# A change to a kernel

A Trainium2 kernel in raw Bass. Each change is traced through the code before it is run; then its result is given, and at the end why.

## The inputs

From the reference program:

~~~python
kernel_name = 'mk_macaron_d1_jaxref_r8_b293f8'
~~~

The reference program's inputs, by name, type and shape:

~~~text
L0_attn_x: float32 [2, 2048, 128]
L0_attn_rope_cos: float32 [508, 4]
L0_attn_rope_sin: float32 [508, 4]
L0_attn_wq: float32 [128, 128]
L0_attn_wk: float32 [128, 128]
L0_attn_wv: float32 [128, 128]
L0_attn_wo: float32 [128, 128]
L0_attn_q_norm_w: float32 [8]
L0_attn_k_norm_w: float32 [8]
L0_ffn_gate_w: float32 [8, 128]
L0_ffn_w_gate: float32 [8, 128, 176]
L0_ffn_w_up: float32 [8, 128, 176]
L0_ffn_w_down: float32 [8, 176, 128]
L0_ffn_sw_gate: float32 [128, 176]
L0_ffn_sw_up: float32 [128, 176]
L0_ffn_sw_down: float32 [176, 128]
L0_ffn_shared_gate_w: float32 [1, 128]
~~~

## The kernel

This version passes the check below. Parts that the changes do not touch are left out, as marked.

~~~python
from contextlib import ExitStack
import concourse.bass as bass
from concourse import mybir
F32 = mybir.dt.float32
F32R = mybir.dt.float32r
BF16 = mybir.dt.bfloat16
ALU = mybir.AluOpType
ACT = mybir.ActivationFunctionType
AX = mybir.AxisListType
P = 128
D = 128
BATCH, SEQ = 2, 2048
T = BATCH * SEQ
NT = T // P
BLK = 512
NB = T // BLK
TPB = BLK // P
BPS = SEQ // BLK
# ... lines 19 to 21 left out
CH = -(-R // P)
HEADS, HD = 16, 8
HD1 = HD + 1
BH = BATCH * HEADS
PATCH = 508
KT = SEQ // P
LN_EPS, RMS_EPS = 1e-5, 1e-6
BUFS = 3
# ... lines 30 to 33 left out
MR = 3
# ... lines 35 to 40 left out
def build(nc, x_in, rope_cos, rope_sin, wq, wk, wv, wo, q_norm_w, k_norm_w, gate_w, w_gate, w_up,
# ... lines 42 to 50 left out
    with ExitStack() as ctx:
# ... lines 52 to 55 left out
        ps = ctx.enter_context(nc.psum_tensor("ps", [P, 8, BLK], F32))
# ... lines 57 to 65 left out
        block_rows = sb("block_rows", [P, NB, P])
# ... lines 67 to 82 left out
        with ExitStack() as weights_ctx:
            raw_w = [weights_ctx.enter_context(nc.sbuf_tensor("raw_" + w, [P, CH * P], F32))
                     for w in ("wgate", "wup", "wdown")]
            load_phase(nc, sem, sb, locals())
            norm_phase(nc, sem, "n1", ps, x, stats, xnT, ident, gateT, logits,
                       split=list(zip(raw_w, (wgate, wup, wdown))))
# ... lines 89 to 92 left out
        qkv_phase(nc, sem, ps, xnT, (wqT, wkT, wvT), norm_w, head_mean, block_rows, swap, rope,
# ... lines 94 to 96 left out
        output_phase(nc, sem, ps, x, stats, woT, block_rows, o_rows, den_rows)
# ... lines 98 to 101 left out
def load_phase(nc, sem, sb, g):
    ps, ident, raw_w = g["ps"], g["ident"], g["raw_w"]
# ... lines 104 to 109 left out
    turned = sem("ld_turned")
    copied = sem("ld_copied")
    lows = sem("ld_lows")
    with ExitStack() as tmp:
# ... lines 114 to 126 left out
        def _(sp):
# ... lines 128 to 138 left out
            for i, t in enumerate(("rope_cos", "rope_sin")):
                head = P - first_turned
                sp.dma_start(raw_rope[first_turned:P, i, 0, :], g[t][0:head, :]).then_inc(consts, 16)
                sp.dma_start(raw_rope[:, i, 1:TPB, :],
# ... lines 143 to 146 left out
        def _(pool):
# ... lines 148 to 159 left out
            pool.dma_start(g["block_rows"][:], g["c_block_rows"]).then_inc(loaded, 16)
# ... lines 161 to 164 left out
        def _(act):
# ... lines 166 to 170 left out
            for i, w in enumerate(("wgate", "wup", "wdown")):
                act.wait_ge(w_loaded[i], 16 * (2 if i < 2 else 3))
                hi = g[w][HI][:] if i < 2 else g[w][HI][:].rearrange("p c d -> p (c d)")
                act.activation(hi, raw_w[i][:], ACT.Copy).then_inc(rounded, 1)
        @block.tensor
        def _(pe):
            pe.wait_ge(consts, 16 * 16)
            for i in range(4):
                pe.transpose(ps[:, i, 0:D], raw[:, i, :], ident[:]).then_inc(turned, 1)
            pe.transpose(ps[:, 4, 0:E + 1], raw_gate[:], ident[0:E + 1, 0:E + 1]).then_inc(turned, 1)
            pe.matmul(ps[:, 5, 0:2], dim_rows[:], raw_nw[:], start=True, stop=True).then_inc(turned, 1)
            for i in range(2):
                for n in range(TPB):
                    last = pe.transpose(ps[0:HD // 2, 6 + i, n * P:(n + 1) * P], raw_rope[:, i, n, :], ident[:])
                last.then_inc(turned, 1)
            pe.wait_ge(lows, 4)
            for i in range(2):
                pe.wait_ge(copied, 7 + i)
                pe.matmul(ps[:, i, :], pair_rows[:, i, :], ropeT[:, i, :], start=True, stop=True).then_inc(turned, 1)
        @block.vector
        def _(dve):
# ... lines 192 to 204 left out
            dve.wait_ge(turned, 6)
            small = [(g[w], ps[:, i, 0:D]) for i, w in enumerate(("wqT", "wkT", "wvT"))]
            small.append((g["gateT"], ps[:, 4, 0:E + 1]))
            for parts, made in small:
                dve.tensor_copy(parts[HI][:, 0:made.shape[-1]], made).then_inc(copied, 1)
            dve.tensor_copy(g["woT"][:], ps[:, 3, 0:D]).then_inc(copied, 1)
            dve.tensor_scalar(g["norm_w"][:, 0:1], ps[:, 5, 0:1], float(HD) ** -0.5, None, ALU.mult).then_inc(copied, 1)
            for i in range(2):
                dve.wait_ge(turned, 7 + i)
                dve.tensor_copy(ropeT[:, i, :], ps[0:HD // 2, 6 + i, :]).then_inc(copied, 1)
            dve.wait_ge(copied, 4)
            for parts, made in small:
                n = made.shape[-1]
                dve.tensor_tensor(parts[LO][:, 0:n], made, parts[HI][:, 0:n].bitcast(F32), ALU.subtract).then_inc(lows, 1)
# ... lines 219 to 221 left out
            for i in range(2):
                dve.wait_ge(turned, 9 + i)
# ... lines 224 to 228 left out
def norm_phase(nc, sem, tag, ps, x, stats, xnT, ident, gateT=None, logits=None,
               split=()):
    step = sem(tag + "_step")
    rooted = sem(tag + "_rooted")
    normed = sem(tag + "_normed")
    turned = sem(tag + "_turned")
# ... lines 235 to 240 left out
    TURNED, SCORED, BACK, BANKS = 0, 3, 5, 3
    NE = E + 1
    with ExitStack() as tmp:
# ... lines 244 to 248 left out
        mean = tb("mean", [P, NT])
        between = tb("between", [P, NT])
        spread = tb("spread", [P, NT])
        var = tb("var", [P, NT])
        std = tb("std", [P, NT])
        rstd = tb("rstd", [P, NT])
        xn = tb("xn", [P, 2, TPB, D])
# ... lines 256 to 258 left out
        def _(dve):
            even, odd = stats[:, :, 0:3], stats[:, :, 3:6]
            dve.tensor_tensor(total[:], even[:, :, 1], odd[:, :, 1], ALU.add).then_inc(step, 1)
            dve.tensor_tensor(diff[:], even[:, :, 1], odd[:, :, 1], ALU.subtract).then_inc(step, 1)
            dve.tensor_tensor(within[:], even[:, :, 2], odd[:, :, 2], ALU.add).then_inc(step, 1)
            dve.wait_ge(step, 3)
            dve.scalar_tensor_tensor(between[:], diff[:], 0.25, diff[:], ALU.mult, ALU.mult).then_inc(step, 1)
            dve.tensor_scalar(spread[:], within[:], 1.0 / D, LN_EPS, ALU.mult, ALU.add).then_inc(step, 1)
            dve.tensor_scalar(mean[:], total[:], 0.5, None, ALU.mult).then_inc(step, 1)
            dve.wait_ge(step, 6)
            dve.tensor_tensor(var[:], between[:], spread[:], ALU.add).then_inc(step, 1)
            dve.wait_ge(rooted, 1)
            dve.reciprocal(rstd[:], std[:]).then_inc(step, 1)
            dve.wait_ge(step, 8)
            def low(b):
                dve.wait_ge(rounded, b + 1)
                cols = slice(b * BLK, (b + 1) * BLK)
                dve.tensor_tensor(xnT[LO][:, cols], ps[:, TURNED + b % BANKS, :], xnT[HI][:, cols].bitcast(F32),
                                  ALU.subtract).then_inc(rest, 1)
            for b in range(NB):
                if b >= 2:
                    dve.wait_ge(turned, b - 1)
                for j in range(TPB):
                    n = b * TPB + j
                    last = dve.tensor_scalar(xn[:, b % 2, j, :], x[:, n, :], mean[:, n:n + 1], rstd[:, n:n + 1],
                                             ALU.subtract, ALU.mult)
                last.then_inc(normed, 1)
                if b >= 1:
                    low(b - 1)
            low(NB - 1)
        @block.tensor
        def _(pe):
# ... lines 291 to 298 left out
            def turn_back(b):
# ... lines 300 to 302 left out
                for j in range(TPB):
                    last = pe.transpose(ps[:, BACK + b % 2, j * NE:(j + 1) * NE], scoresT[:, b % 2, j * P:(j + 1) * P],
                                        ident[0:NE, 0:NE])
                last.then_inc(back, 1)
            for b in range(NB + 4):
                if b < NB:
                    pe.wait_ge(normed, b + 1)
                    if b >= BANKS:
                        pe.wait_ge(rest, b - BANKS + 1)
                    for j in range(TPB):
                        last = pe.transpose(ps[:, TURNED + b % BANKS, j * P:(j + 1) * P], xn[:, b % 2, j, :], ident[:])
                    last.then_inc(turned, 1)
                if gateT is not None and 2 <= b < NB + 2:
# ... lines 316 to 319 left out
        def _(act):
            act.wait_ge(step, 7)
            act.activation(std[:], var[:], ACT.Sqrt).then_inc(rooted, 1)
            for b in range(NB + 4):
                if b < NB:
                    act.wait_ge(turned, b + 1)
                    act.activation(xnT[HI][:, b * BLK:(b + 1) * BLK], ps[:, TURNED + b % BANKS, :], ACT.Copy).then_inc(rounded, 1)
                if gateT is not None and 2 <= b < NB + 2:
# ... lines 328 to 331 left out
                    act.activation(scoresT[:, n % 2, :], ps[0:NE, SCORED + n % 2, :], ACT.Copy).then_inc(scored_kept, 1)
                if gateT is not None and b >= 4:
                    n = b - 4
                    act.wait_ge(back, n + 1)
                    act.activation(logits[:, n * TPB:(n + 1) * TPB, :],
                                   ps[:, BACK + n % 2, 0:TPB * NE].rearrange("p (n e) -> p n e", e=NE),
                                   ACT.Copy).then_inc(kept, 1)
        if split:
            @block.gpsimd
            def _(pool):
                for raw, parts in split:
                    hi, lo = (a[:] if len(a.shape) == 2 else a[:].rearrange("p c d -> p (c d)") for a in parts)
                    pool.tensor_tensor(lo, raw[:], hi.bitcast(F32), ALU.subtract)
def routing_phase(nc, sem, tag, ps, logits, rank, identb, combT):
    step = sem(tag + "_step")
    shifted = sem(tag + "_shifted")
    exped = sem(tag + "_exped")
    split = sem(tag + "_split")
    turned = sem(tag + "_turned")
    kept = sem(tag + "_kept")
    NE = E + 1
    with ExitStack() as tmp:
# ... lines 354 to 365 left out
        parts = tb("parts", [P, NT, 3, NE], BF16)
# ... lines 367 to 370 left out
        def _(dve):
            count = [0]
            def then(ins):
                count[0] += 1
                ins.then_inc(step, 1)
                dve.wait_ge(step, count[0])
            lg = logits[:, :, 0:E]
            then(dve.tensor_reduce(top[:, 0, :], lg, AX.X, ALU.max))
            dve.tensor_tensor(ex[:], lg, wide(top[:, 0, :]), ALU.subtract).then_inc(shifted, 1)
            dve.wait_ge(exped, 2)
            then(dve.tensor_reduce(top[:, 1, :], ex[:], AX.X, ALU.add))
            then(dve.reciprocal(top[:, 2, :], top[:, 1, :]))
            then(dve.tensor_tensor(prob[:], ex[:], wide(top[:, 2, :]), ALU.mult))
            then(dve.tensor_reduce(top[:, 0, :], prob[:], AX.X, ALU.max))
            then(dve.tensor_tensor(key[:], prob[:], wide(top[:, 0, :]), ALU.is_equal))
            then(dve.tensor_tensor(key[:], key[:], rank[:].unsqueeze(1).broadcast_to([P, NT, E]), ALU.mult))
            then(dve.tensor_reduce(top[:, 3, :], key[:], AX.X, ALU.max))
            then(dve.tensor_tensor(first[:], key[:], wide(top[:, 3, :]), ALU.is_equal))
            then(dve.scalar_tensor_tensor(rest[:], first[:], -2.0, prob[:], ALU.mult, ALU.add))
            then(dve.tensor_reduce(top[:, 1, :], rest[:], AX.X, ALU.max))
            then(dve.tensor_tensor(key[:], rest[:], wide(top[:, 1, :]), ALU.is_equal))
            then(dve.tensor_tensor(key[:], key[:], rank[:].unsqueeze(1).broadcast_to([P, NT, E]), ALU.mult))
            then(dve.tensor_reduce(top[:, 3, :], key[:], AX.X, ALU.max))
# ... lines 394 to 401 left out
            then(dve.tensor_copy(parts[:, :, 0, :], comb[:]))
            then(dve.tensor_tensor(resid[:], comb[:], parts[:, :, 0, :], ALU.subtract))
            then(dve.tensor_copy(parts[:, :, 1, :], resid[:]))
            dve.tensor_tensor(parts[:, :, 2, :], resid[:], parts[:, :, 1, :], ALU.subtract).then_inc(split, 1)
        @block.scalar
        def _(act):
# ... lines 408 to 410 left out
            for b in range(NB):
                act.wait_ge(turned, b + 1)
                act.activation(combT[:, b * BLK:(b + 1) * BLK],
                               ps[0:3 * NE, b % 2, :].bitcast(BF16)[:, 0:BLK], ACT.Copy).then_inc(kept, 1)
        @block.tensor
        def _(pe):
            pe.wait_ge(split, 1)
            for b in range(NB):
                if b >= 2:
                    pe.wait_ge(kept, b - 1)
                for j in range(TPB):
                    last = pe.transpose(ps[0:3 * NE, b % 2, :].bitcast(BF16)[:, j * P:(j + 1) * P],
                                        parts[:, b * TPB + j, :, :].rearrange("p a e -> p (a e)"), identb[:])
                last.then_inc(turned, 1)
def expert_phase(nc, sem, tag, ps, x, xnT, wgate, wup, wdown, expert_rows, combT, ident, stats=None,
# ... lines 426 to 428 left out
    spread = sem(tag + "_spread")
# ... lines 430 to 436 left out
    turned = sem(tag + "_turned")
    added = sem(tag + "_added")
    stored = sem(tag + "_stored")
# ... lines 440 to 444 left out
    with ExitStack() as tmp:
# ... lines 446 to 454 left out
        def over_blocks(eng, first, turn):
            first()
            with eng.Fori(0, NB // 2 - 1) as it:
                for par in range(2):
                    turn(it * 2 + par, par, False)
            turn(NB - 2, 0, False)
            turn(NB - 1, 1, True)
        @block.tensor
        def _(pe):
            def up(blk, par, c):
                n, i, cols = blk * CH + c, (par + c) % 2, slice(c * P, (c + 1) * P)
# ... lines 466 to 468 left out
                for bank, w, done in ((GATE, wgate, gated), (UP, wup, upped)):
# ... lines 470 to 472 left out
                    last.then_inc(done, 1)
                pe.matmul(ps[:, SPREAD + i, :], expert_rows[:, cols], combT[:, tokens],
                          start=True, stop=True).then_inc(spread, 1)
            def down(blk, par, c):
# ... lines 477 to 479 left out
                at = slot[par * CH + c]
                for m, (wp, hp) in enumerate(PASSES):
                    last = pe.matmul(ps[:, Y, :], wdown[wp][0:rows[c], c, :], hidden[hp][0:rows[c], at, :],
# ... lines 483 to 489 left out
            def turn(blk, par, last):
                for c in range(3, CH + 3):
                    if c < CH:
                        up(blk, par, c)
                    elif not last:
                        up(blk + 1, 1 - par, c - CH)
                    if c - 2 < CH:
                        down(blk, par, c - 2)
                    elif not last:
                        down(blk + 1, 1 - par, c - 2 - CH)
                pe.wait_ge(summed_kept, blk + 1 + PRIME)
                pe.wait_ge(added, blk + PRIME)
                for j in range(TPB):
                    tr = pe.transpose(ps[:, YT, j * P:(j + 1) * P], yT[:, j * P:(j + 1) * P], ident[:])
                tr.then_inc(turned, 1)
            over_blocks(pe, first, turn)
        @block.scalar
        def _(act):
            def gate(blk, par, c):
                i = (par + c) % 2
                act.wait_ge(gated, blk * CH + c + 1)
                act.activation(silu[:, i, :], ps[:, GATE + i, :], ACT.Silu).then_inc(silued, 1)
            def round_hidden(blk, par, c):
                act.wait_ge(weighted, blk * CH + c + 1)
                act.activation(hidden[HI][:, slot[par * CH + c], :], full[:, (par + c) % 2, :], ACT.Copy).then_inc(rounded, 1)
# ... lines 515 to 518 left out
            def turn(blk, par, last):
                for c in range(1, CH + 1):
                    if c + 1 < CH:
                        gate(blk, par, c + 1)
                    elif not last:
                        gate(blk + 1, 1 - par, c + 1 - CH)
                    if c < CH:
                        round_hidden(blk, par, c)
                    elif not last:
                        round_hidden(blk + 1, 1 - par, 0)
                act.wait_ge(summed, blk + 1)
                act.activation(yT[:], ps[:, Y, :], ACT.Copy).then_inc(summed_kept, 1)
            prime(act, summed_kept)
            over_blocks(act, first, turn)
        @block.vector
        def _(dve):
            def weigh(blk, par, c):
                n, i = blk * CH + c, (par + c) % 2
# ... lines 537 to 540 left out
                dve.wait_ge(spread, n + 1)
# ... lines 542 to 547 left out
            def turn(blk, par, last):
                for c in range(3, CH + 3):
                    if c < CH:
                        weigh(blk, par, c)
                    elif not last:
                        weigh(blk + 1, 1 - par, c - CH)
                dve.wait_ge(turned, blk + 1)
                tiles = x[:, bass.ds(blk * TPB, TPB), :].rearrange("p n d -> p (n d)")
                dve.scalar_tensor_tensor(tiles, ps[:, YT, :], 0.5, tiles, ALU.mult, ALU.add).then_inc(added, 1)
                if stats is not None:
                    dve.wait_ge(added, blk + 1 + PRIME)
                    for j in range(TPB):
                        dve.bn_stats(stats[:, bass.ds(blk * TPB + j, 1), :].rearrange("p n s -> p (n s)"),
                                     x[:, bass.ds(blk * TPB + j, 1), :].rearrange("p n d -> p (n d)"))
            prime(dve, added)
            over_blocks(dve, first, turn)
        @block.gpsimd
        def _(pool):
            with pool.Fori(0, NB // 2) as it:
                for n2 in range(2 * CH):
                    pool.wait_ge(rounded, it * 2 * CH + n2 + 1)
                    pool.tensor_tensor(hidden[LO][:, slot[n2], :], full[:, n2 % 2, :],
                                       hidden[HI][:, slot[n2], :].bitcast(F32), ALU.subtract).then_inc(hidden_ready, 1)
        if out_dram is not None:
            @block.sync
            def _(sp):
                with sp.Fori(0, NB) as blk:
                    sp.wait_ge(added, blk + 1 + PRIME)
                    sp.dma_start(out_dram[:, bass.ds(blk * TPB, TPB), :],
                                 x[:, bass.ds(blk * TPB, TPB), :]).then_inc(stored, 16)
                sp.wait_ge(stored, 16 * NB)
def qkv_phase(nc, sem, ps, xnT, weights, norm_w, head_mean, block_rows, swap, rope, ident, v, q_rows,
              k_rows):
    projected = sem("qk_projected")
    v_projected = sem("qk_v_projected")
    v_kept = sem("qk_v_kept")
    squared = sem("qk_squared")
    meaned = sem("qk_meaned")
    eps_set = sem("qk_eps_set")
    rooted = sem("qk_rooted")
    inverted = sem("qk_inverted")
    turned = sem("qk_turned")
    turned_kept = sem("qk_turned_kept")
    spread = sem("qk_spread")
    spread_kept = sem("qk_spread_kept")
    normed = sem("qk_normed")
    swapped = sem("qk_swapped")
    cosed = sem("qk_cosed")
    sined = sem("qk_sined")
    roped = sem("qk_roped")
    part0 = sem("qk_part0")
    rest1 = sem("qk_rest1")
    part1 = sem("qk_part1")
    part2 = sem("qk_part2")
    stored = [sem(f"qk_stored{i}") for i in range(2)]
# ... lines 603 to 609 stand in the diff
        def tb(name, shape, dt=F32):
            return tmp.enter_context(nc.sbuf_tensor("qk_" + name, shape, dt))
        eps = tb("eps", [P, 1])
        sq = tb("sq", [P, 2, 2, BLK])
        root = tb("root", [P, FACTORS])
        inv = tb("inv", [P, FACTORS])
        invT = tb("invT", [FACTORS, P])
        rstd = tb("rstd", [P, 2, 2, BLK])
        qn = tb("qn", [P, 2, 2, BLK])
        left = tb("left", [P, 2, 2, BLK])
        parts = tb("parts", [P, 2, 2, 3, BLK], BF16)
        block = tmp.enter_context(nc.Block())
        @block.tensor
        def _(pe):
            def project(m):
                cols = ORDER[m] * BLK
                for i in range(2):
                    if m >= 2:
                        pe.wait_ge(normed, 2 * (m - 2) + i + 1)
                    for n, (wp, xp) in enumerate(PASSES):
                        last = pe.matmul(ps[:, QK + 2 * (m % 2) + i, :], weights[i][wp][:], xnT[xp][:, cols:cols + BLK],
                                         start=(n == 0), stop=(n == len(PASSES) - 1))
                    last.then_inc(projected, 1)
            def project_v(m):
                if m >= 1:
                    pe.wait_ge(v_kept, m)
                for j in range(TPB):
                    tokens = slice(ORDER[m] * BLK + j * P, ORDER[m] * BLK + (j + 1) * P)
                    for n, (xp, wp) in enumerate(PASSES):
                        last = pe.matmul(ps[:, V, j * D:(j + 1) * D], xnT[xp][:, tokens], weights[2][wp][:],
                                         start=(n == 0), stop=(n == len(PASSES) - 1))
                last.then_inc(v_projected, 1)
            def mean(m):
                if m >= 1:
                    pe.wait_ge(rooted, m)
                for i in range(2):
                    pe.wait_ge(squared, 2 * m + i + 1)
                    for j in range(TPB):
                        at = (i * TPB + j) * HEADS
                        last = pe.matmul(ps[:, MEAN, at:at + HEADS], sq[:, m % 2, i, j * P:(j + 1) * P], head_mean[:],
                                         start=True, stop=True)
# ... lines 651 to 660 stand in the diff
                pe.wait_ge(inverted, m + 1)
                pe.transpose(ps[:, MEAN, FACTORS:2 * FACTORS], inv[:], ident[:]).then_inc(turned, 1)
# ... lines 663 to 737 stand in the diff
                                             rstd[:, par, i, :], ALU.mult, ALU.mult).then_inc(normed, 1)
                if m < len(turned_blocks):
                    for i in range(2):
                        dve.wait_ge(normed, 2 * m + i + 1)
                        dve.tensor_tensor(left[:, par, i, :], qn[:, par, i, :], rope[:, 0, :], ALU.mult).then_inc(cosed, 1)
                    for i in range(2):
                        dve.wait_ge(swapped, 2 * m + i + 1)
                        dve.tensor_tensor(rstd[:, par, i, :], ps[:, SWAP, :], rope[:, 1, :], ALU.mult).then_inc(sined, 1)
                    for i in range(2):
                        dve.wait_ge(cosed, 2 * m + i + 1)
# ... lines 748 to 762 stand in the diff
                for i in range(2):
                    pool.wait_ge(part1, 2 * m + i + 1)
                    pool.tensor_tensor(parts[:, m % 2, i, 2, :], left[:, m % 2, i, :], parts[:, m % 2, i, 1, :],
                                       ALU.subtract).then_inc(part2, 1)
        @block.sync
        def _(sp):
            for m in range(NB):
                b, n = divmod(ORDER[m], BPS)
                for i, rows in enumerate((q_rows, k_rows)):
                    sp.wait_ge(part2, 2 * m + i + 1)
                    heads = rows[b * HEADS:(b + 1) * HEADS, :, :, n * BLK:(n + 1) * BLK]
                    sp.dma_start(heads.rearrange("h d j t -> (h d) j t"), parts[:, m % 2, i, :, :]).then_inc(stored[m % 2], 16)
            for i in range(2):
                sp.wait_ge(stored[i], 16 * NB)
def attention_phase(nc, sem, ps, v, identb, q, k, vals, q_rows, k_rows, o_rows, den_rows):
    CHUNKS = SEQ // BLK
    STEPS = KT * CHUNKS
    AHEAD, LAG = 2, 11
    TURNS = BH - AHEAD
    assert TURNS % BUFS == 0 and STEPS % BUFS == 1
    qk_loaded = [sem(f"at_qk_loaded{i}") for i in range(BUFS)]
    max_scored = sem("at_max_scored")
    max_reduced = sem("at_max_reduced")
    max_step = sem("at_max_step")
# ... lines 787 to 795 left out
    SUM_DMAS, LOAD_DMAS = 2 * CHUNKS, 6
    assert PAIRS == [(a, b) for a in range(3) for b in range(3 - a)]
    VSTEPS = 5
    with ExitStack() as tmp:
        def tb(name, shape, dt=F32):
            return tmp.enter_context(nc.sbuf_tensor("at_" + name, shape, dt))
        prob = tb("prob", [P, PROBS, CHUNKS, BLK])
        mx = tb("mx", [P, KT, CHUNKS])
        neg = tb("neg", [P, KT])
        res = tb("res", [P, KT])
        mparts = tb("mparts", [P, MR, KT], BF16)
# ... lines 807 to 809 left out
        S, M, O, X = 0, 3, 6, 7
        @block.gpsimd
        def _(pool):
# ... lines 813 to 820 left out
            with pool.Fori(0, BH // BUFS - 1) as it:
                for i in range(BUFS):
                    replace(it * BUFS + i, i)
            for h in range((BH // BUFS - 1) * BUFS, BH - BUFS):
                replace(h, h % BUFS)
        @block.sync
        def _(sp):
# ... lines 828 to 838 left out
            def store_sums(h):
                sp.wait_ge(sums_kept, h + 1 + PRIME)
                for c in range(CHUNKS):
# ... lines 842 to 844 left out
            def turn(h, i):
                place_maxima(h + 1, (i + 1) % BUFS)
                sp.wait_ge(weighed, (h + 1) * KT + PRIME)
                load(h + BUFS, i)
                store_sums(h)
# ... lines 850 to 853 left out
            with sp.Fori(0, BH // BUFS - 1) as it:
                for i in range(BUFS):
                    turn(it * BUFS + i, i)
            for h in range((BH // BUFS - 1) * BUFS, BH):
                if h < BH - BUFS:
                    turn(h, h % BUFS)
                else:
                    if h < BH - 1:
                        place_maxima(h + 1, (h + 1) % BUFS)
                    store_sums(h)
            sp.wait_ge(sums_stored, 16 * SUM_DMAS * BH + PRIME)
        @block.scalar
        def _(act):
            def exps(h, i, g):
                for c in range(CHUNKS):
                    n = h * STEPS + g * CHUNKS + c
                    act.wait_ge(scored, n + 1)
                    act.activation(prob[:, g % PROBS, c, :], ps[:, S + (i + g * CHUNKS + c) % BUFS, :],
                                   ACT.Exp).then_inc(exped, 1)
            def keep_sums(h):
                act.wait_ge(weighed, (h + 1) * KT + PRIME)
                act.wait_ge(sums_stored, 16 * SUM_DMAS * h + PRIME)
                act.activation(sums[:], ps[:, O, :], ACT.Copy).then_inc(sums_kept, 1)
            def keep_maxima(h):
                act.wait_ge(max_turned, h + 1 + PRIME)
                if not (isinstance(h, int) and h == 0):
                    act.wait_ge(max_placed, 16 * h)
                act.activation(mrows[:], ps[0:MR * KT, X, 0:P], ACT.Copy).then_inc(max_kept, 1)
            def turn(h, i, last=False):
                for g in range(1, KT):
# ... lines 884 to 890 stand in the diff
                    exps(h + 1, i + 1, 0)
                keep_sums(h)
            prime(act, sums_kept)
            keep_maxima(0)
            exps(0, 0, 0)
            with act.Fori(0, TURNS // BUFS) as it:
                for i in range(BUFS):
                    turn(it * BUFS + i, i)
            turn(BH - 2, (BH - 2) % BUFS)
            turn(BH - 1, (BH - 1) % BUFS, last=True)
        @block.tensor
        def _(pe):
            def maxima(h, i, j):
                n, c = h * STEPS + j, j % CHUNKS
                if not (isinstance(n, int) and n < BUFS):
                    pe.wait_ge(max_reduced, n - BUFS + 1)
                pe.matmul(ps[:, M + (i + j) % BUFS, :], q[i][0:MROW, (j // CHUNKS) * P:(j // CHUNKS + 1) * P],
                          k[i][0:MROW, c * BLK:(c + 1) * BLK], start=True, stop=True).then_inc(max_scored, 1)
            def turn_maxima(h):
                pe.wait_ge(max_step, (h + 1) * VSTEPS)
                pe.matmul(ps[0:MR * KT, X, 0:P], mparts[:].rearrange("p a t -> p (a t)"), identb[:],
                          start=True, stop=True).then_inc(max_turned, 1)
            def scores(h, i, g, c):
                n = h * STEPS + g * CHUNKS + c
                if not (isinstance(n, int) and n < BUFS):
                    pe.wait_ge(exped, n - BUFS + 1)
                pe.matmul(ps[:, S + (i + g * CHUNKS + c) % BUFS, :], k[i][:, g * P:(g + 1) * P],
                          q[i][:, c * BLK:(c + 1) * BLK], start=True, stop=True).then_inc(scored, 1)
            def weigh(h, i, g):
                pe.wait_ge(exped, h * STEPS + (g + 1) * CHUNKS)
                if g == 0:
                    pe.wait_ge(values_placed, h + 1)
                    pe.wait_ge(sums_kept, h + PRIME)
                for c in range(CHUNKS):
                    last = pe.matmul(ps[32 * c:32 * c + 32, O, :], vals[i][:, g, :], prob[:, g % PROBS, c, :],
                                     start=(g == 0), stop=(g == KT - 1), skip_group_check=True)
                last.then_inc(weighed, 1)
            def turn(h, i, loads=None, last=False):
                nxt, far = (i + 1) % BUFS, (i + AHEAD) % BUFS
                for g in range(1, KT + 1):
                    if g == LAG + 1 and loads is not None:
                        pe.wait_ge(qk_loaded[far], 16 * LOAD_DMAS * loads)
                    if g == KT and not last:
                        pe.wait_ge(max_placed, 16 * (h + 2))
                    for c in range(CHUNKS):
                        if g < KT:
                            scores(h, i, g, c)
                        elif not last:
                            scores(h + 1, nxt, 0, c)
                        if g <= LAG and not last:
                            maxima(h + 1, nxt, (KT - LAG + g - 1) * CHUNKS + c)
# ... lines 942 to 948 stand in the diff
                pe.wait_ge(qk_loaded[h], 16 * LOAD_DMAS)
                for j in range(STEPS if h == 0 else (KT - LAG) * CHUNKS):
                    maxima(h, h, j)
                if h == 0:
                    turn_maxima(0)
            pe.wait_ge(max_placed, 16)
            for c in range(CHUNKS):
                scores(0, 0, 0, c)
            with pe.Fori(0, TURNS // BUFS) as it:
                for i in range(BUFS):
                    turn(it * BUFS + i, i, loads=it + 1 + (i + AHEAD) // BUFS)
            turn(BH - 2, (BH - 2) % BUFS)
# ... lines 961 to 988 stand in the diff
    inverted = sem("op_inverted")
    spread = sem("op_spread")
    divided = sem("op_divided")
    projected = sem("op_projected")
    added = sem("op_added")
    SPREAD, OUT = 0, 2
    assert BH * BPS == P
    with ExitStack() as tmp:
        def tb(name, shape):
            return tmp.enter_context(nc.sbuf_tensor("op_" + name, shape, F32))
        o = tb("o", [P, NB, BLK])
        den = tb("den", [P, BLK])
        inv = tb("inv", [P, BLK])
        oT = tb("oT", [P, 2, BLK])
        block = tmp.enter_context(nc.Block())
        def load(eng, blk):
            b, n = divmod(blk, BPS)
            eng.dma_start(o[:, blk, :], o_rows[b * HEADS:(b + 1) * HEADS, :, n * BLK:(n + 1) * BLK]).then_inc(loaded[blk % 2], 16)
        @block.sync
        def _(sp):
            sp.dma_start(den[:], den_rows.rearrange("h a (n t) -> (h a n) t", n=BPS)).then_inc(den_loaded, 16)
            for blk in range(0, NB, 2):
                load(sp, blk)
                sp.wait_ge(loaded[0], 16 * (blk // 2 + 1))
        @block.scalar
        def _(act):
            for blk in range(1, NB, 2):
# ... lines 1016 to 1018 left out
        def _(dve):
            dve.wait_ge(den_loaded, 16)
            dve.reciprocal(inv[:], den[:]).then_inc(inverted, 1)
            for blk in range(NB + 1):
                if blk < NB:
                    dve.wait_ge(loaded[blk % 2], 16 * (blk // 2 + 1))
                    dve.wait_ge(spread, blk + 1)
                    if blk >= 2:
                        dve.wait_ge(projected, blk - 1)
                    dve.tensor_tensor(oT[:, blk % 2, :], o[:, blk, :], ps[:, SPREAD + blk % 2, :], ALU.mult).then_inc(divided, 1)
                if blk >= 1:
                    n = blk - 1
                    dve.wait_ge(projected, n + 1)
                    tiles = x[:, n * TPB:(n + 1) * TPB, :].rearrange("p n d -> p (n d)")
                    dve.tensor_tensor(tiles, ps[:, OUT + n % 2, :], tiles, ALU.add).then_inc(added, 1)
                    dve.wait_ge(added, n + 1)
                    for j in range(n * TPB, (n + 1) * TPB):
                        dve.bn_stats(stats[:, j, :], x[:, j, :])
        @block.tensor
        def _(pe):
            pe.wait_ge(inverted, 1)
            for blk in range(NB + 1):
                if blk < NB:
                    if blk >= 2:
                        pe.wait_ge(divided, blk - 1)
                    pe.matmul(ps[:, SPREAD + blk % 2, :], block_rows[:, blk, :], inv[:], start=True, stop=True).then_inc(spread, 1)
                if blk >= 1:
# ... lines 1046 to 1049 left out
                    for j in range(TPB):
                        last = pe.matmul(ps[:, OUT + n % 2, j * D:(j + 1) * D], oT[:, n % 2, j * P:(j + 1) * P], woT[:],
                                         start=True, stop=True)
                    last.then_inc(projected, 1)
# ... lines 1054 to 1057 left out
def _constants():
# ... lines 1059 to 1062 left out
    return {
        "ident": np.eye(P, dtype=np.float32),
        "expert_rows": (expert[:, None] == col[None, :] // I).astype(np.float32),
        "block_rows": np.stack([row[:, None] == (b * HEADS + row[None, :] // HD) * BPS + n
                                for b in range(BATCH) for n in range(BPS)], axis=1).astype(np.float32),
# ... lines 1068 to 1072 left out
        "head_mean": (row[:, None] // HD == np.arange(HEADS)[None, :]).astype(np.float32) / HD,
# ... lines 1074 to 1094 left out
~~~

## The check

Each version is built for the chip and then run in the instruction-level simulator with its race detector on. The run must end, and the outputs must be finite and agree with the reference within bounds. A version can fail by a data race, a semaphore race, a deadlock, NaN or inf, wrong values, a read of memory that it has not written, or a refusal by the build. The simulator fills memory that was never written with NaN and refuses most reads of bytes that still belong to an earlier tile.

## Change 1, to the kernel above

~~~diff
--- before.py
+++ after.py
@@ -603,7 +603,9 @@
     turned_blocks = [b * BPS + BPS - 1 for b in range(BATCH)]
     ORDER = turned_blocks + [n for n in range(NB) if n not in turned_blocks]
     assert len(turned_blocks) <= 2
-    QK, V, SWAP, MEAN, BACK = 0, 4, 5, 6, 7
+    QK, V, MEAN = 0, 4, 6
+    BACK = (7, 5)
+    SWAP = BACK[1]
     FACTORS = 2 * HEADS * TPB
     assert FACTORS == P and (BATCH, BPS) == (2, TPB)
     with ExitStack() as tmp:
@@ -651,10 +653,12 @@
                 last.then_inc(meaned, 1)
             def spread_back(m, i):
                 pe.wait_ge(turned_kept, m + 1)
-                if m or i:
-                    pe.wait_ge(spread_kept, 2 * m + i)
+                if m >= 1:
+                    pe.wait_ge(spread_kept, 2 * (m - 1) + i + 1)
+                    if m - 1 < len(turned_blocks) and BACK[i] == SWAP:
+                        pe.wait_ge(sined, 2 * m)
                 for j in range(TPB):
-                    last = pe.matmul(ps[:, BACK, j * P:(j + 1) * P], block_rows[:, i * TPB + j, :], invT[:],
+                    last = pe.matmul(ps[:, BACK[i], j * P:(j + 1) * P], block_rows[:, i * TPB + j, :], invT[:],
                                      start=True, stop=True)
                 last.then_inc(spread, 1)
             def turn_factors(m):
@@ -663,75 +667,83 @@
             def exchange(m):
                 for i in range(2):
                     pe.wait_ge(normed, 2 * m + i + 1)
-                    if m or i:
-                        pe.wait_ge(sined, 2 * m + i)
+                    pe.wait_ge(spread_kept, 2 * m + 2)
+                    if i:
+                        pe.wait_ge(sined, 2 * m + 1)
                     pe.matmul(ps[:, SWAP, :], swap[:], qn[:, m % 2, i, :], start=True, stop=True).then_inc(swapped, 1)
-            for m in range(NB + 1):
-                if m < NB:
-                    project(m)
-                if m >= 1:
-                    turn_factors(m - 1)
-                if m < NB:
-                    project_v(m)
-                if m >= 1:
-                    spread_back(m - 1, 0)
-                if m < NB:
-                    mean(m)
-                if m >= 1:
-                    spread_back(m - 1, 1)
-                if 1 <= m < 1 + len(turned_blocks):
-                    exchange(m - 1)
+            project(0)
+            project_v(0)
+            for m in range(NB):
+                mean(m)
+                if m < NB - 1:
+                    project(m + 1)
+                turn_factors(m)
+                spread_back(m, 0)
+                spread_back(m, 1)
+                if m < NB - 1:
+                    project_v(m + 1)
+                if m < len(turned_blocks):
+                    exchange(m)
         @block.scalar
         def _(act):
-            def keep_spread(m, i):
-                act.wait_ge(spread, 2 * m + i + 1)
-                act.activation(rstd[:, m % 2, i, :], ps[:, BACK, :], ACT.Copy).then_inc(spread_kept, 1)
+            def square(m, i):
+                act.wait_ge(projected, 2 * m + i + 1)
+                act.activation(sq[:, m % 2, i, :], ps[:, QK + 2 * (m % 2) + i, :], ACT.Square).then_inc(squared, 1)
+            def keep_v(m):
+                act.wait_ge(v_projected, m + 1)
+                b, n = divmod(ORDER[m], BPS)
+                act.activation(v[:, b, :, n * TPB:(n + 1) * TPB, :].rearrange("p h t d -> p t h d"),
+                               ps[:, V, :].rearrange("p (t h d) -> p t h d", t=TPB, h=HEADS),
+                               ACT.Copy).then_inc(v_kept, 1)
             act.wait_ge(eps_set, 1)
-            for m in range(NB + 1):
-                if m < NB:
-                    for i in range(2):
-                        act.wait_ge(projected, 2 * m + i + 1)
-                        act.activation(sq[:, m % 2, i, :], ps[:, QK + 2 * (m % 2) + i, :], ACT.Square).then_inc(squared, 1)
+            square(0, 0)
+            square(0, 1)
+            keep_v(0)
+            for m in range(NB):
+                act.wait_ge(meaned, m + 1)
                 if m >= 1:
-                    act.wait_ge(turned, m)
+                    act.wait_ge(inverted, m)
+                act.activation(root[:].rearrange("p (i h j) -> p i h j", i=2, h=HEADS),
+                               ps[:, MEAN, 0:FACTORS].rearrange("p (i j h) -> p i h j", i=2, j=TPB),
+                               ACT.Sqrt, bias=eps[:]).then_inc(rooted, 1)
+                if m < NB - 1:
+                    square(m + 1, 0)
+                act.wait_ge(turned, m + 1)
+                if m >= 1:
+                    act.wait_ge(spread, 2 * m)
+                act.activation(invT[:], ps[:, MEAN, FACTORS:2 * FACTORS], ACT.Copy).then_inc(turned_kept, 1)
+                if m < NB - 1:
+                    square(m + 1, 1)
+                for i in range(2):
+                    act.wait_ge(spread, 2 * m + i + 1)
+                    act.activation(rstd[:, m % 2, i, :], ps[:, BACK[i], :], ACT.Copy).then_inc(spread_kept, 1)
+                if m < NB - 1:
+                    keep_v(m + 1)
+                for i in range(2):
+                    act.wait_ge(roped if m < len(turned_blocks) else normed, 2 * m + i + 1)
                     if m >= 2:
-                        act.wait_ge(spread, 2 * (m - 1))
-                    act.activation(invT[:], ps[:, MEAN, FACTORS:2 * FACTORS], ACT.Copy).then_inc(turned_kept, 1)
-                if m < NB:
-                    act.wait_ge(v_projected, m + 1)
-                    b, n = divmod(ORDER[m], BPS)
-                    act.activation(v[:, b, :, n * TPB:(n + 1) * TPB, :].rearrange("p h t d -> p t h d"),
-                                   ps[:, V, :].rearrange("p (t h d) -> p t h d", t=TPB, h=HEADS),
-                                   ACT.Copy).then_inc(v_kept, 1)
-                if m >= 1:
-                    keep_spread(m - 1, 0)
-                if m < NB:
-                    act.wait_ge(meaned, m + 1)
-                    if m >= 1:
-                        act.wait_ge(inverted, m)
-                    act.activation(root[:].rearrange("p (i h j) -> p i h j", i=2, h=HEADS),
-                                   ps[:, MEAN, 0:FACTORS].rearrange("p (i j h) -> p i h j", i=2, j=TPB),
-                                   ACT.Sqrt, bias=eps[:]).then_inc(rooted, 1)
-                if m >= 1:
-                    keep_spread(m - 1, 1)
-                if m >= 1:
-                    for i in range(2):
-                        done = roped if m - 1 < len(turned_blocks) else normed
-                        act.wait_ge(done, 2 * (m - 1) + i + 1)
-                        if m >= 3:
-                            act.wait_ge(stored[(m - 1) % 2], 16 * 2 * ((m - 1) // 2))
-                        act.activation(parts[:, (m - 1) % 2, i, 0, :], qn[:, (m - 1) % 2, i, :], ACT.Copy).then_inc(part0, 1)
+                        act.wait_ge(stored[m % 2], 16 * 2 * (m // 2))
+                    act.activation(parts[:, m % 2, i, 0, :], qn[:, m % 2, i, :], ACT.Copy).then_inc(part0, 1)
         @block.vector
         def _(dve):
-            def invert(m):
+            def split(m):
+                par = m % 2
+                for i in range(2):
+                    dve.wait_ge(part0, 2 * m + i + 1)
+                    dve.tensor_tensor(left[:, par, i, :], qn[:, par, i, :], parts[:, par, i, 0, :],
+                                      ALU.subtract).then_inc(rest1, 1)
+                for i in range(2):
+                    dve.wait_ge(rest1, 2 * m + i + 1)
+                    dve.tensor_copy(parts[:, par, i, 1, :], left[:, par, i, :]).then_inc(part1, 1)
+            dve.memset(eps[:], RMS_EPS).then_inc(eps_set, 1)
+            for m in range(NB):
+                par = m % 2
                 dve.wait_ge(rooted, m + 1)
                 if m >= 1:
                     dve.wait_ge(turned, m)
                 dve.reciprocal(inv[:], root[:]).then_inc(inverted, 1)
-            dve.memset(eps[:], RMS_EPS).then_inc(eps_set, 1)
-            invert(0)
-            for m in range(NB):
-                par = m % 2
+                if m >= 1:
+                    split(m - 1)
                 for i in range(2):
                     dve.wait_ge(spread_kept, 2 * m + i + 1)
                     dve.scalar_tensor_tensor(qn[:, par, i, :], ps[:, QK + 2 * par + i, :], norm_w[:, i:i + 1],
@@ -748,15 +760,7 @@
                         dve.wait_ge(sined, 2 * m + i + 1)
                         dve.tensor_tensor(qn[:, par, i, :], left[:, par, i, :], rstd[:, par, i, :],
                                           ALU.add).then_inc(roped, 1)
-                if m < NB - 1:
-                    invert(m + 1)
-                for i in range(2):
-                    dve.wait_ge(part0, 2 * m + i + 1)
-                    dve.tensor_tensor(left[:, par, i, :], qn[:, par, i, :], parts[:, par, i, 0, :],
-                                      ALU.subtract).then_inc(rest1, 1)
-                for i in range(2):
-                    dve.wait_ge(rest1, 2 * m + i + 1)
-                    dve.tensor_copy(parts[:, par, i, 1, :], left[:, par, i, :]).then_inc(part1, 1)
+            split(NB - 1)
         @block.gpsimd
         def _(pool):
             for m in range(NB):
@@ -884,7 +888,7 @@
                     if not (isinstance(h, int) and h == 0 and g < PROBS):
                         act.wait_ge(weighed, h * KT + max(g - PROBS, -1) + 1 + PRIME)
                     exps(h, i, g)
-                    if g == LAG + 2 and not last:
+                    if g == LAG + 3 and not last:
                         keep_maxima(h + 1)
                 if not last:
                     act.wait_ge(weighed, (h + 1) * KT - PROBS + 1 + PRIME)
@@ -942,7 +946,7 @@
                         elif g > LAG and loads is not None:
                             maxima(h + AHEAD, far, (g - LAG - 1) * CHUNKS + c)
                     weigh(h, i, g - 1)
-                    if g == LAG + 1 and not last:
+                    if g == LAG + 2 and not last:
                         turn_maxima(h + 1)
             prime(pe, weighed, max_turned)
             for h in range(AHEAD):
@@ -961,28 +965,36 @@
             turn(BH - 1, (BH - 1) % BUFS, last=True)
         @block.vector
         def _(dve):
-            def maxima(h, i):
-                for j in range(STEPS):
-                    dve.wait_ge(max_scored, h * STEPS + j + 1)
-                    dve.tensor_reduce(mx[:, j // CHUNKS, j % CHUNKS:j % CHUNKS + 1], ps[:, M + (i + j) % BUFS, :],
-                                      AX.X, ALU.max).then_inc(max_reduced, 1)
+            def reduce(h, i, j):
+                dve.wait_ge(max_scored, h * STEPS + j + 1)
+                dve.tensor_reduce(mx[:, j // CHUNKS, j % CHUNKS:j % CHUNKS + 1], ps[:, M + (i + j) % BUFS, :],
+                                  AX.X, ALU.max).then_inc(max_reduced, 1)
+            def turn(h, i, last=False):
+                for j in range(VSTEPS - 1, STEPS):
+                    reduce(h, i, j)
                 at = h * VSTEPS
                 dve.wait_ge(max_reduced, h * STEPS + STEPS)
                 dve.tensor_reduce(neg[:], mx[:], AX.X, ALU.max, negate=True).then_inc(max_step, 1)
-                dve.wait_ge(max_step, at + 1)
                 dve.wait_ge(max_turned, h + PRIME)
-                dve.tensor_copy(mparts[:, 0, :], neg[:]).then_inc(max_step, 1)
-                dve.wait_ge(max_step, at + 2)
-                dve.tensor_tensor(res[:], neg[:], mparts[:, 0, :], ALU.subtract).then_inc(max_step, 1)
-                dve.wait_ge(max_step, at + 3)
-                dve.tensor_copy(mparts[:, 1, :], res[:]).then_inc(max_step, 1)
-                dve.wait_ge(max_step, at + 4)
-                dve.tensor_tensor(mparts[:, 2, :], res[:], mparts[:, 1, :], ALU.subtract).then_inc(max_step, 1)
+                for step in range(1, VSTEPS):
+                    dve.wait_ge(max_step, at + step)
+                    if not last:
+                        reduce(h + 1, (i + 1) % BUFS, step - 1)
+                    if step == 1:
+                        dve.tensor_copy(mparts[:, 0, :], neg[:]).then_inc(max_step, 1)
+                    elif step == 2:
+                        dve.tensor_tensor(res[:], neg[:], mparts[:, 0, :], ALU.subtract).then_inc(max_step, 1)
+                    elif step == 3:
+                        dve.tensor_copy(mparts[:, 1, :], res[:]).then_inc(max_step, 1)
+                    else:
+                        dve.tensor_tensor(mparts[:, 2, :], res[:], mparts[:, 1, :], ALU.subtract).then_inc(max_step, 1)
+            for j in range(VSTEPS - 1):
+                reduce(0, 0, j)
             with dve.Fori(0, TURNS // BUFS) as it:
                 for i in range(BUFS):
-                    maxima(it * BUFS + i, i)
+                    turn(it * BUFS + i, i)
             for h in range(TURNS, BH):
-                maxima(h, h % BUFS)
+                turn(h, h % BUFS, last=(h == BH - 1))
 def output_phase(nc, sem, ps, x, stats, woT, block_rows, o_rows, den_rows):
     den_loaded = sem("op_den_loaded")
     loaded = [sem(f"op_loaded{i}") for i in range(2)]
~~~

### Trace

1. Hunks in order.
 - Bank map: `BACK` becomes the pair (7, 5), and `SWAP` is bank 5, shared with `BACK[1]`. MEAN stays 6, V 4, QK 0 to 3.
 - `spread_back`: new waits on `spread_kept` and `sined`; target bank is `BACK[i]`.
 - `exchange` and the PE order: adds `spread_kept` 2m+2; the loop runs mean, project, turn, two spreads, project_v, exchange.
 - qkv ACT order: squares and `keep_v` for m+1 are interleaved, and `part0` closes trip m.
 - qkv DVE: `split(m-1)` follows the reciprocal of m; `left`, `parts`, `part0`, `rest1`, `part1`.
 - Attention ACT: `keep_maxima(h + 1)` moves to g = LAG+3.
 - Attention PE: `turn_maxima(h + 1)` moves to g = LAG+2.
 - Attention DVE: four reductions of head h+1 move between the `max_step` steps of head h; `mx`, `mparts`, `max_scored`, `max_reduced`.

2. Bank 5 is shared. Can a spread overwrite a swap result still being read? `spread_back(1,1)` waits `sined` 2 and `spread_back(2,1)` waits `sined` 4, so both swaps of the previous block have been consumed. At m=3 block 2 had no exchange, and `spread_kept` 6 covers ACT's read. In the other direction `exchange(m)` waits `spread_kept` 2m+2, and its i=1 matmul waits `sined` 2m+1. Bank 7 is guarded by `spread_kept` 2(m-1)+1. Bank 5 is ordered both ways.

3. MEAN, bank 6. `mean(m+1)` is issued after `spread_back(m,0)`, which waited `turned_kept` m+1, so ACT's read of columns 128 to 255 is over. `rooted` covers the lower columns. `turn_factors` waits `inverted`, which follows `rooted`. No two engines meet in this bank.

4. SBUF buffers of qkv. `sq` of m+1 replaces m-1, whose matmuls finished before `meaned` m+1. `root` waits `inverted` m, `inv` waits `turned` m, and `invT` waits `spread` 2m. ACT's `rstd` write at m comes after its own wait on `roped` or `normed` of m-2. DVE rewrites `qn` at m after `split(m-2)` waited `part0`, and exchange reads were covered by `swapped`. `left` in `split(m)` replaces data that pool read for m-2: `part0` of m followed `stored`, which followed `part2`. All are ordered.

5. Does the qkv order hang? At m=0, squared reaches 2, then meaned 1, rooted 1, inverted 1, turned 1, turned_kept 1, and spread 1 and 2. ACT's `square(1,0)` needs projected 3, issued by `project(1)` ahead of the turn. `keep_v(1)` needs v_projected 2, whose PE wait is `v_kept` 1, already met. `roped` needs `exchange(0)`, which PE reaches. At m=2 ACT waits `stored[0]` at 32, fed by `split(0)` in DVE trip 1. At m=7, `split(6)` precedes the norm and `split(7)` closes. It ends.

6. Attention steady state. Does DVE's early `reduce(h + 1, ..., step - 1)` find its scores? For PE turn h, maxima of h+1 end at g=11 with j = 15·4+c. DVE turn h+1 then needs scores 0 to 3 of h+2. PE issues these at g=12: `(g - LAG - 1) * CHUNKS + c` gives 0 to 3. `turn_maxima(h + 1)` comes at g=13. In g=13, j=7 waits for reduction j=4, which DVE takes first in its next turn, after finishing the steps; those steps need only the earlier `max_turned`. This runs. `keep_maxima` at g=14 still lies before `max_placed` is needed at g=16.

7. Tail. PE turn 30 has no `loads`, but head 31's first scores were issued in turn 29. DVE turn 31 has `last=True` and asks for no head 32. Closed.

8. Prologue. Does the first head satisfy the same dependency? The unchanged PE code runs `for h in range(AHEAD):` and for h=0 issues `maxima(h, h, j)` for all 64 steps (KT=16, CHUNKS=4), then `if h == 0: turn_maxima(0)`. Only afterwards does the loop reach h=1. `turn_maxima(0)` begins with `pe.wait_ge(max_step, (h + 1) * VSTEPS)`, that is `max_step` >= 5. At that point PE has raised `max_scored` to at most 64.

9. DVE at the same time. It reduces j=0 to 3, enters turn(0,0), reduces j=4 to 63, and waits `max_reduced` 64, which is met. The negated reduce brings `max_step` to 1. `max_turned` >= PRIME is supplied by `prime(pe, weighed, max_turned)`. At step=1, `max_step` >= 1 is met; then `if not last` calls `reduce(1, 1, 0)`. Its wait is `max_scored` >= 1·64+0+1 = 65. The copy that would raise `max_step` to 2 stands behind it on the same queue.

10. Could anything else free either side? `max_scored` is raised only by the maxima matmuls, and the prime call does not name it. `max_step` is raised only by the five DVE instructions; the complete DVE block is printed and primes nothing. The 65th score is on PE's queue behind the wait for 5. The Trainium skill's account of the engines gives each its own instruction stream, synchronized only through semaphores, and its TensorE page lets only weight loads be pulled ahead, with matmuls kept in program order. PE stays at 5 wanted and 1 present; DVE stays at 65 wanted and 64 present. In the former code `maxima(0, ...)` ran all five steps without touching head 1.

11. Weighing. qkv closes everywhere, with the shared bank 5 as its riskiest access, covered by `sined` and `spread_kept`. The steady attention loop is consistent, but before it starts PE and DVE wait on each other on every schedule. The forecast is a hang in the attention prologue, with no earlier fault found.

Verdict before the run: it deadlocks (chance of passing: 2 in 100).

### Result

The version deadlocked.

~~~text
DeadlockException: Deadlock detected!
simulate(): machine quiescent with 15 timeline(s) still parked — deadlock:
  Core 0: PE waits for DVE, DVE waits for PE.
  The program has branches, so an instruction said to be still to come may never run.
  Core 0: PE is stuck at I-10109 (Matmult, kernel.py:915): at_max_step (Sem181) is 1 and m
~~~

## Trying a fix

Steps 8 to 10 found this. Line 915 is the matmul in `turn_maxima`; `at_max_step` is 1 where head 0 wants 5, and the message is cut after "and m". Head 0 must finish its steps before reducing head 1, a cure independent of the load order in left-out lines.

~~~diff
--- before.py
+++ after.py
@@ -970,5 +970,5 @@
                 dve.tensor_reduce(mx[:, j // CHUNKS, j % CHUNKS:j % CHUNKS + 1], ps[:, M + (i + j) % BUFS, :],
                                   AX.X, ALU.max).then_inc(max_reduced, 1)
-            def turn(h, i, last=False):
+            def turn(h, i, ahead=True):
                 for j in range(VSTEPS - 1, STEPS):
                     reduce(h, i, j)
@@ -979,5 +979,5 @@
                 for step in range(1, VSTEPS):
                     dve.wait_ge(max_step, at + step)
-                    if not last:
+                    if ahead:
                         reduce(h + 1, (i + 1) % BUFS, step - 1)
                     if step == 1:
@@ -991,9 +991,12 @@
             for j in range(VSTEPS - 1):
                 reduce(0, 0, j)
+            turn(0, 0, ahead=False)
+            for j in range(VSTEPS - 1):
+                reduce(1, 1, j)
             with dve.Fori(0, TURNS // BUFS) as it:
                 for i in range(BUFS):
-                    turn(it * BUFS + i, i)
-            for h in range(TURNS, BH):
-                turn(h, h % BUFS, last=(h == BH - 1))
+                    turn(it * BUFS + i + 1, (i + 1) % BUFS)
+            for h in range(TURNS + 1, BH):
+                turn(h, h % BUFS, ahead=(h < BH - 1))
 def output_phase(nc, sem, ps, x, stats, woT, block_rows, o_rows, den_rows):
     den_loaded = sem("op_den_loaded")
~~~

Head 0 now raises `max_step` to 5 with 64 scores, so PE passes `turn_maxima(0)` and issues head 1, whose first four reductions follow. The loop covers heads 1 to 30 with banks shifted by one, and head 31 closes without looking ahead; every reduction occurs once. Counts and bank rotation agree with PE. The remaining risk is a fault in the later attention schedule that the early hang hid, which looks small. Chance of passing: 90 in 100.

The patched version passed the check.

The run confirms that letting head 0 finish its five steps before head 1's reductions removes the cycle, and that the shifted loop and tail close in the simulator; the patched version was not run on a chip. The patch cures the fault. It gives up the overlap for head 0 only: heads 0 to 30 were to take four reductions between their steps, and now heads 1 to 30 do. The bank map and the qkv order were not tested alone.

## Why change 1 failed

The deciding rule comes from the code: an increment must not stand behind a wait that depends on it. Before the change, head 0's five steps needed no score beyond head 0's 64, so `turn_maxima(0)` could stand ahead of every head 1 matmul. A chip would hang as well, by the rule of separate instruction streams given in step 10; not run there.

The trace in hindsight. Steps 8 to 10 decided it. The message confirms PE's stop and the mutual wait; its printed part does not show DVE's values. Step 9 takes `max_turned` >= PRIME from `prime(pe, weighed, max_turned)`, whose body is left out. That doubt does not matter here, because DVE's wait for 65 blocks it even once `max_turned` is met. The pass of the patched version supports the steady loop of step 6, with its DVE trips shifted by one head, the tail of step 7, and, in the simulator, the qkv closures of steps 2 to 5, since the patch leaves the qkv lines alone.

To carry over. When work of the next loop item is moved between the steps of the current one, run the prologue by hand: check that the producing engine issues the next item's first pieces before it waits for any step of the current item that now stands behind the work on them.
